# A change to a kernel

A Trainium2 kernel in raw Bass. Each change is traced through the code before it is run; then its result is given, and at the end why.

## The inputs

From the reference program:

~~~python
kernel_name = 'mk_macaron_d1_jaxref_r4_d79e43'
~~~

The reference program's inputs, by name, type and shape:

~~~text
L0_attn_x: float32 [16, 512, 256]
L0_attn_wq: float32 [256, 256]
L0_attn_w_down: float32 [256, 128]
L0_attn_wk_up: float32 [128, 256]
L0_attn_wv_up: float32 [128, 256]
L0_attn_wo: float32 [256, 256]
L0_ffn_gate_w: float32 [64, 256]
L0_ffn_gate_b: float32 [64]
L0_ffn_w1: float32 [64, 176, 256]
L0_ffn_w2: float32 [64, 256, 176]
L0_ffn_w3: float32 [64, 176, 256]
L0_ffn_ws1: float32 [352, 256]
L0_ffn_ws2: float32 [256, 352]
L0_ffn_ws3: float32 [352, 256]
~~~

## The kernel

This version passes the check below. Parts that the changes do not touch are left out, as marked.

~~~python
import concourse.bass as bass
from concourse import mybir
from contextlib import ExitStack
F32 = mybir.dt.float32
BF16 = mybir.dt.bfloat16
I32 = mybir.dt.int32
U32 = mybir.dt.uint32
ALU = mybir.AluOpType
ACT = mybir.ActivationFunctionType
AX = mybir.AxisListType
P = 128
B, T, D = 16, 512, 256
TOK = B * T
NT = T // P
DC = D // P
E, K, CAP = 64, 6, 128
I = 176
IH = I // 2
SI = 2 * I
SJ = [128, 128, SI - 256]
ROW = D + E
DUMMY = TOK
H, HD = 16, 16
EPS = 1e-5
RING = 2
def token_stats(nc, dve, x, stats, mv):
    for t in range(NT):
        nc.vector.bn_stats(stats[:, t, :], x[:, t, :])
    dve.drain()
    for t in range(NT):
        last = nc.vector.bn_aggr(mv[:, t, :], stats[:, t, :])
    return last
def token_scales(nc, pool, mv, rstd, shift, w):
    nc.gpsimd.tensor_tensor(rstd[:], mv[:, :, 1], w.eps[:], ALU.add)
    nc.gpsimd.tensor_tensor(shift[:], mv[:, :, 0], w.minus_one[:], ALU.mult)
    pool.drain()
    nc.gpsimd.tensor_tensor(rstd[:], rstd[:], w.minus_half[:], ALU.pow)
    pool.drain()
    return nc.gpsimd.tensor_tensor(shift[:], shift[:], rstd[:], ALU.mult)
def token_normalise(nc, x, rstd, shift, xn):
    for t in range(NT):
        last = nc.scalar.activation(xn[:, t, 0:D], x[:, t, :], ACT.Identity, bias=shift[:, t:t + 1],
                                    scale=rstd[:, t:t + 1])
    return last
def wait_count(eng, semaphore, count):
    if not isinstance(count, int) or count > 0:
        eng.wait_ge(semaphore, count)
def route_and_share(nc, w, dram, src, acc, tag):
    N = B
    XR = 4
    with ExitStack() as ctx:
        def sb(name, shape, dt=F32):
            return ctx.enter_context(nc.sbuf_tensor(f"{tag}_{name}", shape, dt))
        def ps(name, shape, dt=F32):
            return ctx.enter_context(nc.psum_tensor(f"{tag}_{name}", shape, dt))
        def sem(name):
            return ctx.enter_context(nc.semaphore(f"{tag}_{name}"))
# ... lines 58 to 60 left out
        row = [sb(f"row{u}", [P, NT, ROW]) for u in range(2)]
# ... lines 62 to 121 left out
        setup_done = sem("setup_done")
        def loop(eng, chunk):
            for u in range(XR):
                chunk(u, 0, u, XR)
            with eng.Fori(1, N // XR - 1) as i:
                for u in range(XR):
                    chunk(XR * i + u, i, u, XR)
            for u in range(XR):
                chunk(N - XR + u, N // XR - 1, u, XR - 1 - u)
        def later(i, u, steps):
            return i + (u + steps) // XR, (u + steps) % XR
        with nc.Block() as block:
            @block.sync
            def _(sp):
                for u in range(2):
                    sp.dma_start(x[u][:], src[u]).then_inc(x_loaded[u], 16)
                sp.dma_start(ws1T[:], dram.ws1T).then_inc(shared_loaded, 16)
                sp.dma_start(ws3T[:], dram.ws3T).then_inc(shared_loaded, 16)
                for j in range(3):
                    sp.dma_start(ws2T[0:SJ[j], j, :], dram.ws2T[j * P:j * P + SJ[j], :]).then_inc(shared_loaded, 16)
                def chunk(c, i, u, left):
                    if left >= 2:
                        to_i, to_u = later(i, u, 2)
                        wait_count(sp, acc_stored[to_u], 16 * to_i)
                        sp.dma_start(x[to_u][:], src[c + 2]).then_inc(x_loaded[to_u], 16)
                    sp.wait_ge(xn_ready, c + 1)
                    sp.wait_ge(probs_ready, c + 1)
                    sp.dma_start(dram.rows_chunks[c], row[u % 2][:]).then_inc(rows_stored[u % 2], 16)
                    sp.wait_ge(acc_ready, 2 * c + 2)
                    sp.dma_start(acc[c], x[u][:]).then_inc(acc_stored[u], 16)
                loop(sp, chunk)
                for u in range(XR):
                    sp.wait_ge(acc_stored[u], 16 * N // XR)
                for u in range(2):
                    sp.wait_ge(rows_stored[u], 16 * N // 2)
            @block.gpsimd
            def _(pool):
                def scales(c):
                    wait_count(pool, xn_ready, c)
                    pool.wait_ge(stats_ready, c + 1)
                    token_scales(nc, pool, mv, rstd, shift, w).then_inc(scales_ready, 1)
                scales(0)
                with pool.Fori(1, N) as c:
                    scales(c)
            @block.scalar
            def _(act):
                def evacuate(c):
                    for h in range(DC):
                        act.wait_ge(turned, DC * c + h + 1)
                        nc.scalar.copy(xnT[:, h, :], p_turn[:]).then_inc(xnT_ready, 1)
                def normalise(c, i, u):
                    wait_count(act, rows_stored[u % 2], 16 * (XR // 2 * i + u // 2))
                    act.wait_ge(scales_ready, c + 1)
                    token_normalise(nc, x[u], rstd, shift, row[u % 2]).then_inc(xn_ready, 1)
                normalise(0, 0, 0)
                evacuate(0)
                def write_down(c):
                    act.wait_ge(picked_ready, c + 1)
                    wait_count(act, table_added, c)
                    nc.scalar.activation(who[:, :, :, 0, :].rearrange("p t k e -> p (t k) e"),
                                         pick[:].rearrange("p t k e -> p (t k) e"), ACT.Copy, scale=w.lane[:, 0:1])
                    for t in range(NT):
                        ins = nc.scalar.activation(who[:, t, :, 1, :], pick[:, t, :, :], ACT.Copy,
                                                   scale=tile_no[:, t:t + 1])
                    ins.then_inc(who_ready, 1)
                def chunk(c, i, u, left):
                    act.wait_ge(shifted_ready, c + 1)
                    nc.scalar.activation(expd[:], shifted[:], ACT.Exp).then_inc(exp_ready, 1)
                    for j in range(3):
                        n = (u + j) % RING
                        m = SJ[j]
                        act.wait_ge(hidden_ready, 3 * c + j + 1)
                        act.wait_ge(up_ready, 3 * c + j + 1)
                        nc.scalar.activation(silu[n][0:m, :], p_up[n][0][0:m, :], ACT.Silu).then_inc(silu_ready, 1)
                        if j == 0 and left:
                            normalise(c + 1, *later(i, u, 1))
                    write_down(c)
                    if left:
                        evacuate(c + 1)
                loop(act, chunk)
            @block.vector
            def _(dve):
# ... lines 204 to 211 left out
                def statistics(c, i, u):
                    dve.wait_ge(x_loaded[u], 16 * i + 16)
                    wait_count(dve, scales_ready, c)
                    token_stats(nc, dve, x[u], stats, mv).then_inc(stats_ready, 1)
                def multiply(c, u, j):
                    n = (u + j) % RING
                    m = SJ[j]
                    dve.wait_ge(silu_ready, 3 * c + j + 1)
                    nc.vector.tensor_tensor(hidden[j][0:m, :], silu[n][0:m, :], p_up[n][1][0:m, :],
                                            ALU.mult).then_inc(hidden_ready, 1)
                def slots(c, r):
                    if r == 0:
                        wait_count(dve, table_added, c)
                    for t in range(2 * r, 2 * r + 2):
                        for k in range(K):
                            ins = nc.vector.tensor_scalar(at_slot[:, t, k, :], slot_no[:], rank[:, t, k:k + 1],
                                                          None, ALU.is_equal)
                    ins.then_inc(slots_ready, 1)
# ... lines 230 to 304 left out
            def _(pe):
                def turn(c, p, h):
                    pe.wait_ge(xn_ready, c + 1)
                    wait_count(pe, xnT_ready, DC * c + h)
                    for t in range(NT):
                        last = nc.tensor.transpose(p_turn[:, t * P:(t + 1) * P], row[p][:, t, h * P:(h + 1) * P],
                                                   w.ident[:])
                    last.then_inc(turned, 1)
# ... lines 313 to 317 left out
                def add_to_table(c):
                    pe.wait_ge(slots_ready, 2 * c + 2)
                    pe.wait_ge(who_ready, c + 1)
                    for t in range(NT):
                        for k in range(K):
                            ins = nc.tensor.matmul(p_table[:, 0:2 * E], at_slot[:, t, k, :],
                                                   who[:, t, k, :, :].rearrange("p a e -> p (a e)"),
                                                   start=False, stop=True, skip_group_check=True)
                    ins.then_inc(table_added, 1)
# ... lines 327 to 368 left out
def experts(nc, w, dram, acc, tag):
    WR = 4
    with ExitStack() as ctx:
        def sb(name, shape, dt=F32):
            return ctx.enter_context(nc.sbuf_tensor(f"{tag}_{name}", shape, dt))
        def ps(name, shape, dt=F32):
            return ctx.enter_context(nc.psum_tensor(f"{tag}_{name}", shape, dt))
        def sem(name):
            return ctx.enter_context(nc.semaphore(f"{tag}_{name}"))
# ... lines 378 to 399 left out
        with nc.Block() as block:
            @block.sync
            def _(sp):
                def load(e, q, s):
                    sp.dma_start(w13[s][:], dram.w13[e]).then_inc(weights_loaded[s], 16)
                    sp.dma_start(w2[s][:], dram.w2[e]).then_inc(weights_loaded[s], 16)
                for s in range(WR):
                    load(s, 0, s)
                with sp.Fori(1, E // WR) as q:
                    for s in range(WR):
                        sp.wait_ge(y_ready, WR * q + s - WR + 1)
                        load(WR * q + s, q, s)
            @block.gpsimd
            def _(pool):
                def gather(e, s):
                    nc.gpsimd.indirect_dma_start(
                        out=got[s][:], out_offset=None, in_=dram.rows,
                        in_offset=bass.IndirectOffsetOnAxis(ap=w.slot_token[:, e:e + 1].bitcast(U32), axis=0),
                    ).then_inc(gathered[s], 16)
                def add(e, s):
                    nc.gpsimd.indirect_dma_start(
                        out=acc, out_offset=bass.IndirectOffsetOnAxis(
                            ap=w.slot_token[:, e:e + 1].bitcast(U32), axis=0),
                        in_=y[s][:], in_offset=None, compute_op=ALU.add).then_inc(added, 16)
                pool.sem_inc(y_free, WR)
                for e in range(WR):
                    gather(e, e)
                for e in range(E):
                    pool.wait_ge(y_scaled, e + 1)
                    if e > 0:
                        pool.wait_ge(added, 16 * e)
                        pool.sem_inc(y_free, 1)
                    add(e, e % WR)
                    if e + WR < E:
                        gather(e + WR, e % WR)
                pool.wait_ge(added, 16 * E)
            @block.scalar
            def _(act):
                def silus(i):
                    for s in range(2):
                        wait_count(act, hidden_ready, 2 * i)
                        act.wait_ge(up_ready, 2 * i + s + 1)
                        nc.scalar.activation(silu[s][:], p_up[s][0:IH, 0:2, :], ACT.Silu).then_inc(silu_ready, 1)
                silus(0)
                with act.Fori(1, E // 2) as i:
                    silus(i)
            @block.vector
            def _(dve):
                def bring(e, q, s):
                    dve.wait_ge(turned, e + 1)
                    nc.vector.tensor_copy(xT[s % 2][:], p_turn[s % 2][:]).then_inc(xT_ready, 1)
                def multiply(e, q, s):
                    dve.wait_ge(silu_ready, e + 1)
                    nc.vector.tensor_tensor(hidden[s % 2][:], silu[s % 2][:], p_up[s % 2][0:IH, 2:4, :],
                                            ALU.mult).then_inc(hidden_ready, 1)
                def scale(e, q, s):
                    dve.wait_ge(y_ready, e + 1)
                    dve.wait_ge(y_free, e + 1)
                    nc.vector.tensor_scalar(y[s][:], p_y[s % 2][:], got[s][:, bass.ds(e + D, 1)], 0.5,
                                            ALU.mult, ALU.mult).then_inc(y_scaled, 1)
                pipeline(dve, bring, multiply, scale)
            @block.tensor
            def _(pe):
                def turn(e, q, s):
                    pe.wait_ge(gathered[s], 16 * q + 16)
                    for h in range(DC):
                        ins = nc.tensor.transpose(p_turn[s % 2][:, h, :], got[s][:, h * P:(h + 1) * P], w.ident[:])
                    ins.then_inc(turned, 1)
                def up(e, q, s):
                    pe.wait_ge(weights_loaded[s], 32 * q + 32)
                    pe.wait_ge(xT_ready, e + 1)
                    for g in range(4):
                        for h in range(DC):
                            ins = nc.tensor.matmul(p_up[s % 2][0:IH, g, :], w13[s][:, h, g * IH:(g + 1) * IH],
                                                   xT[s % 2][:, h, :], start=(h == 0), stop=(h == DC - 1))
                    ins.then_inc(up_ready, 1)
                def down(e, q, s):
                    pe.wait_ge(hidden_ready, e + 1)
                    for g in range(2):
                        ins = nc.tensor.matmul(p_y[s % 2][:], hidden[s % 2][:, g, :], w2[s][:, g, :],
                                               start=(g == 0), stop=(g == 1))
                    ins.then_inc(y_ready, 1)
                pipeline(pe, turn, up, down)
def pipeline(eng, first, second, third):
    first(0, 0, 0)
    first(1, 0, 1)
# ... lines 486 to 498 left out
HIGH, MIDDLE, LOW = range(3)
Q_SLOTS = [HIGH, HIGH, MIDDLE, HIGH, LOW, MIDDLE]
K_SLOTS = [HIGH, MIDDLE, HIGH, LOW, HIGH, MIDDLE]
SR = HD * len(Q_SLOTS)
MASK = 4
TOP = 3
QUADS = H // 4
HP = 32
PAGE = 64
SCALE = HD ** -0.5
SCORE_BANKS, MISC_BANKS, OUT_BANKS = 4, 2, 2
GROUPS = "ABC"
GROUP_BANKS = {"A": 4, "B": 4, "C": 2}
def score_pieces(group, n):
    if group == "A":
        return [(n, 3, 0, 512)]
    if group == "B":
        return [(n, 2, 0, 384), (n, 0, 384, 128)]
    return [(2 * n, 1, 0, 256), (2 * n + 1, 1, 256, 256)]
def banks_of(kind, quad, group):
    return [(kind, quad, group, k) for k in range(GROUP_BANKS[group])]
def quads_maxima(quads):
    return [s for g in quads for x in GROUPS for s in banks_of("S1", g, x)]
Q_TILES, K_TILES = (0, 2), (1, 3)
PROJECT = [("XT", 0), ("XT", 1), ("LAT", 0), ("Q", 0), ("K", 0), ("SWAP", 0), ("Q", 1), ("SWAP", 1), ("HIGH", 0),
           ("K", 1), ("SWAP", 2), ("HIGH", 1), ("SPLIT", 0), ("STATS", 0), ("SWAP", 3), ("SPLIT", 1), ("STATS", 1),
           ("HIGH", 2), ("STATS", 2), ("HIGH", 3), ("SPLIT", 2), ("STATS", 3), ("SPLIT", 3), ("NORM",)]
MAX_AFTER = 6
MAXIMA = (quads_maxima([0, 1]) + [("NEG", 0)] + quads_maxima([2, 3])[:MAX_AFTER] + [("MAX", 0)]
          + quads_maxima([2, 3])[MAX_AFTER:])
def quads_probs(first, last):
    steps = []
    for g in range(first, last):
        steps += banks_of("S2", g, "A")
        if g > first:
            steps += [("PV", g - 1, "C")]
        steps += banks_of("S2", g, "B") + [("PV", g, "A")]
        if g > first:
            steps += [("OUT", g - 1)]
        steps += banks_of("S2", g, "C") + [("PV", g, "B")]
    return steps + [("PV", last - 1, "C")]
OUTPUTS = (quads_probs(0, QUADS) + [("V", 0), ("OUT", QUADS - 1), ("V", 1),
                                    ("AT", 0), ("AT", 1), ("WO", 0), ("WO", 1)])
PE_TIME = {"S1": 2, "S2": 2, "PV": 9, "OUT": 9, "AT": 9, "WO": 17, "XT": 9, "LAT": 17, "Q": 17, "K": 9, "V": 9}
def spread(main, side, first, last):
    out, side, done = [], list(side), 0
    total, count, given = sum(PE_TIME.get(s[0], 0) for s in main), len(side), 0
    for step in main:
        out.append(step)
        done += PE_TIME.get(step[0], 0)
        while side and given < count * (done / total - first) / (last - first):
            out.append(side.pop(0))
            given += 1
    return out + side
def without(steps, *kinds):
    return [s for s in steps if s[0] not in kinds]
STACKS = [("STACK", g) for g in range(QUADS)]
AHEAD = STACKS + [("V", 0), ("V", 1)]
FIRST_TURN = PROJECT + AHEAD
SECOND_TURN = spread(MAXIMA, PROJECT, 0.0, 0.6) + AHEAD
def with_late_maxima(steps):
    return steps[:LATE_NEG] + [("NEG", 1)] + steps[LATE_NEG:LATE_MAX] + [("MAX", 1)] + steps[LATE_MAX:]
def with_stacks(steps):
    out = list(steps)
    for g in range(QUADS):
        at = max(out.index(("S2", g, "C", GROUP_BANKS["C"] - 1)), out.index(("SPLIT", K_TILES[g // 2])))
        if g:
            at = max(at, out.index(("STACK", g - 1)))
        out.insert(at + 1, ("STACK", g))
    return out
LATE_NEG, LATE_MAX = 1, 12
TURN = with_stacks(with_late_maxima(spread(spread(OUTPUTS, PROJECT, 0.0, 0.65), MAXIMA, 0.0, 1.0)))
TURN_WITHOUT_NORM = without(TURN, "STATS", "NORM")
NEXT_TO_LAST_TURN = with_late_maxima(spread(without(OUTPUTS, "V"), MAXIMA, 0.0, 1.0))
LAST_TURN = with_late_maxima(without(OUTPUTS, "V"))
MISC_STEPS = {"XT", "Q", "LAT", "K", "V", "OUT", "AT", "WO", "MAX"}
def count_misc(steps):
    return sum(s[0] in MISC_STEPS for s in steps)
def count_scores(steps):
    return sum(s[0] in ("S1", "S2") for s in steps)
class Places:
    def __init__(self, banks, earlier):
        self.before = [sum(number * len(range(n, uses, banks)) for uses, number in earlier) for n in range(banks)]
        self.banks, self.n = banks, 0
    def next(self):
        bank, used = self.n % self.banks, self.before[self.n % self.banks] + self.n // self.banks
        self.n += 1
        return bank, used
def attention(nc, w, dram, src, dst, tag):
    with ExitStack() as ctx:
        def sb(name, shape, dt=F32):
            return ctx.enter_context(nc.sbuf_tensor(f"{tag}_{name}", shape, dt))
        def ps(name, shape, dt=F32):
            return ctx.enter_context(nc.psum_tensor(f"{tag}_{name}", shape, dt))
        def sem(name):
            return ctx.enter_context(nc.semaphore(f"{tag}_{name}"))
        wq = sb("wq", [P, DC, D])
        w_down = sb("w_down", [P, DC, P])
        wk, wv = sb("wk", [P, D]), sb("wv", [P, D])
        wo = sb("wo", [P, DC, D])
        cos, sin = sb("cos", [P, T]), sb("sin", [P, T])
# ... lines 600 to 610 left out
        parts = [sb(f"parts{r}", [P, 3, T], BF16) for r in range(4)]
        qs = [sb(f"qs{u}", [P, H, T], BF16) for u in range(2)]
        ks = [sb(f"ks{u}", [P, H, T], BF16) for u in range(2)]
# ... lines 614 to 618 left out
        attnT = xnT
        smax = sb("smax", [P, NT, H])
        smax_rest = sb("smax_rest", [P, NT, H])
        smax_parts = [sb(f"smax_parts{n}", [P, NT, P], BF16) for n in range(2)]
        smaxT = [sb(f"smaxT{n}", [TOP * H // 2, T], BF16) for n in range(2)]
        p_score = [ps(f"p_score{n}", [P, T]) for n in range(SCORE_BANKS)]
        p_out = [ps(f"p_out{n}", [P, T]) for n in range(OUT_BANKS)]
# ... lines 626 to 629 left out
        mask_ready, mask_placed = sem("mask_ready"), sem("mask_placed")
        x_loaded = sem("x_loaded")
        residual_loaded = sem("residual_loaded")
        stats_ready, scales_ready, xn_ready = sem("stats_ready"), sem("scales_ready"), sem("xn_ready")
        rope_ready, high_ready, rest_ready = sem("rope_ready"), sem("high_ready"), sem("rest_ready")
        middle_ready, low_ready = sem("middle_ready"), sem("low_ready")
        parts_stored = [sem(f"parts_stored{r}") for r in range(4)]
        stack_loaded = [sem(f"stack_loaded{g}") for g in range(QUADS)]
        misc_ready = [sem(f"misc_ready{n}") for n in range(MISC_BANKS)]
        misc_free = [sem(f"misc_free{n}") for n in range(MISC_BANKS)]
        score_ready = [sem(f"score_ready{n}") for n in range(SCORE_BANKS)]
        score_free = [sem(f"score_free{n}") for n in range(SCORE_BANKS)]
        smax_parts_ready = sem("smax_parts_ready")
        smax_stored = [sem(f"smax_stored{e}") for e in range(2)]
        smax_loaded = [sem(f"smax_loaded{e}") for e in range(2)]
        quad_done, outT_ready = sem("quad_done"), sem("outT_ready")
        result_stored = sem("result_stored")
        def maxima(step, b, u):
            return (0, b + 1, 1 - u) if step[1] == 0 else (1, b, u)
        def places(b):
            if isinstance(b, int) and b < 0:
                earlier = [(FIRST_TURN, b + 2)]
            elif isinstance(b, int) and b == B - 1:
                earlier = [(FIRST_TURN, 1), (SECOND_TURN, 1), (TURN, B - 2), (NEXT_TO_LAST_TURN, 1)]
            else:
                earlier = [(FIRST_TURN, 1), (SECOND_TURN, 1), (TURN, b)]
            return (Places(MISC_BANKS, [(count_misc(steps), number) for steps, number in earlier]),
                    Places(SCORE_BANKS, [(count_scores(steps), number) for steps, number in earlier]))
        def turns(eng, turn):
            turn(-2, 0, FIRST_TURN, *places(-2))
            turn(-1, 1, SECOND_TURN, *places(-1))
            for b in range(2):
                turn(b, b, TURN, *places(b))
            with eng.Fori(1, B // 2 - 2) as i:
                for u in range(2):
                    turn(2 * i + u, u, TURN, *places(2 * i + u))
            turn(B - 4, 0, TURN, *places(B - 4))
            turn(B - 3, 1, TURN_WITHOUT_NORM, *places(B - 3))
            turn(B - 2, 0, NEXT_TO_LAST_TURN, *places(B - 2))
            turn(B - 1, 1, LAST_TURN, *places(B - 1))
        with nc.Block() as block:
            @block.sync
            def _(sp):
                sp.dma_start(x[:], src[0]).then_inc(x_loaded, 16)
                for to, fro in ((wq[:], dram.wq), (w_down[:], dram.w_down), (wk[:], dram.wk), (wv[:], dram.wv),
                                (wo[:], dram.wo), (cos[:], dram.cos), (sin[:], dram.sin),
                                (residual[SR:SR + MASK, :, :].rearrange("p t d -> p (t d)"), dram.mask)):
                    sp.dma_start(to, fro).then_inc(setup_loaded, 16)
                sp.wait_ge(ones_ready, 2)
                sp.wait_ge(mask_ready, 1)
                for u in range(2):
                    for row, to in enumerate((qs, ks)):
                        sp.dma_start(to[u][SR:SR + MASK, :, :],
                                     mask16[SR:SR + MASK, row, :].unsqueeze(1).to_broadcast([MASK, H, T])
                                     ).then_inc(mask_placed, 16)
                sp.dma_start(residual[:], src[0]).then_inc(residual_loaded, 16)
                def store_parts(r, j, u):
                    sp.wait_ge(low_ready, 4 * j + r + 1)
                    half = r // 2
                    sp.dma_start(dram.parts[j, r % 2, :, half * P:(half + 1) * P, :].rearrange("s p t -> p s t"),
                                 parts[r][:]).then_inc(parts_stored[r], 16)
                def stack(g, j, u):
                    heads = slice(4 * g, 4 * g + 4)
                    for kind, to, slots in ((0, qs, Q_SLOTS), (1, ks, K_SLOTS)):
                        sp.wait_ge(parts_stored[2 * (g // 2) + kind], 16 * j + 16)
                        for s, part in enumerate(slots):
                            sp.dma_start(to[u][s:SR:len(slots), heads, :],
                                         dram.parts[j, kind, part, 4 * g * HD:(4 * g + 4) * HD, :]
                                         .rearrange("(h d) t -> d h t", d=HD)).then_inc(stack_loaded[g], 16)
                def turn(b, u, steps, misc, scores):
                    n, j = b + 1, b + 2
                    last_scores = {}
                    for step in steps:
                        if step[0] in MISC_STEPS:
                            m, used = misc.next()
                        if step[0] in ("S1", "S2"):
                            place = scores.next()
                            if step[0] == "S2":
                                last_scores[step[1]] = place
                        if step == ("XT", 1) and ("STATS", 0) in steps:
                            sp.wait_ge(misc_free[m], used + 1)
                            sp.dma_start(x[:], src[j + 1]).then_inc(x_loaded, 16)
                        if step[0] == "SPLIT":
                            store_parts(step[1], j, u)
                        elif step[0] == "STACK":
                            if step[1] in last_scores:
                                bank, used = last_scores[step[1]]
                                sp.wait_ge(score_ready[bank], used + 1)
                            stack(step[1], j, u)
                        elif step[0] == "MAX":
                            e, of, parity = maxima(step, b, u)
                            sp.wait_ge(misc_free[m], used + 1)
                            sp.dma_start(dram.smax[parity, e], smaxT[e][:]).then_inc(smax_stored[e], 16)
                            sp.wait_ge(smax_stored[e], 16 * of + 16)
                            sp.dma_start(qs[parity][SR + MASK:SR + MASK + TOP, e * H // 2:(e + 1) * H // 2, :],
                                         dram.smax[parity, e].rearrange("(s h) t -> s h t", s=TOP)
                                         ).then_inc(smax_loaded[e], 16)
                        elif step == ("WO", 1):
                            sp.wait_ge(misc_free[m], used + 1)
                            sp.dma_start(dst[b], residual[:]).then_inc(result_stored, 16)
                            if steps is not LAST_TURN:
                                sp.wait_ge(result_stored, 16 * b + 16)
                                sp.dma_start(residual[:], src[b + 1]).then_inc(residual_loaded, 16)
                turns(sp, turn)
                sp.wait_ge(result_stored, 16 * B)
            @block.gpsimd
            def _(pool):
                def scales(n):
                    wait_count(pool, xn_ready, n)
                    pool.wait_ge(stats_ready, n + 1)
                    token_scales(nc, pool, mv, rstd, shift, w).then_inc(scales_ready, 1)
                def turn(b, u, steps, misc, scores):
                    n, j = b + 1, b + 2
                    for step in steps:
                        if step[0] == "SWAP":
                            r = step[1]
                            pool.wait_ge(pairs_ready, 4 * j + r + 1)
                            nc.gpsimd.tensor_tensor(swapped[r % 2][:], swapped[r % 2][:], sin[:], ALU.mult)
                            nc.gpsimd.tensor_tensor(qk[r][:], qk[r][:], cos[:], ALU.mult)
                            pool.drain()
                            nc.gpsimd.tensor_tensor(qk[r][:], qk[r][:], swapped[r % 2][:], ALU.add
                                                    ).then_inc(rope_ready, 1)
                        elif step[0] == "HIGH":
                            r = step[1]
                            pool.wait_ge(high_ready, 4 * j + r + 1)
                            nc.gpsimd.tensor_tensor(qk[r][:], qk[r][:], parts[r][:, HIGH, :],
                                                    ALU.subtract).then_inc(rest_ready, 1)
                        elif step[0] == "SPLIT":
                            r = step[1]
                            pool.wait_ge(middle_ready, 4 * j + r + 1)
                            nc.gpsimd.tensor_tensor(parts[r][:, LOW, :], qk[r][:], parts[r][:, MIDDLE, :],
                                                    ALU.subtract).then_inc(low_ready, 1)
                        elif step == ("STATS", NT - 1):
                            scales(j + 1)
                scales(0)
                for u in range(2):
                    pool.drain()
                    nc.gpsimd.memset(ks[u][SR:SR + MASK + TOP, :, :], 1.0).then_inc(ones_ready, 1)
                pool.drain()
                turns(pool, turn)
            @block.scalar
            def _(act):
                def normalise(n):
                    act.wait_ge(scales_ready, n + 1)
                    token_normalise(nc, x, rstd, shift, x).then_inc(xn_ready, 1)
                def turn(b, u, steps, misc, scores):
                    n, j = b + 1, b + 2
                    def bank():
                        m, used = misc.next()
                        return m, used + 1
                    for step in steps:
# ... lines 781 to 789 left out
                        elif kind == "PV" and step[2] == "C":
                            act.wait_ge(quad_done, QUADS * b + step[1] + 1)
                            nc.scalar.copy(outT[step[1] % OUT_BANKS][:], p_out[step[1] % OUT_BANKS][:]
                                           ).then_inc(outT_ready, 1)
# ... lines 794 to 797 left out
                        elif kind in ("Q", "K"):
                            r = (Q_TILES if kind == "Q" else K_TILES)[step[1]]
                            m, use = bank()
                            wait_count(act, low_ready, 4 * j)
                            act.wait_ge(misc_ready[m], use)
                            nc.scalar.copy(qk[r][:], p_misc[m][:]).then_inc(misc_free[m], 1)
# ... lines 804 to 807 left out
                        elif kind == "V":
# ... lines 809 to 812 left out
                            for s in range(2):
                                ins = nc.scalar.copy(v[u][:, 2 * step[1] + s, :, 0:HD],
                                                     p_misc[m][:, s * D:(s + 1) * D].rearrange("p (h d) -> p h d", d=HD))
                            ins.then_inc(misc_free[m], 1)
                        elif kind == "AT":
                            m, use = bank()
                            act.wait_ge(misc_ready[m], use)
                            nc.scalar.copy(attnT[:, step[1], :], p_misc[m][:]).then_inc(misc_free[m], 1)
                        elif kind == "MAX":
                            m, use = bank()
                            e, of, _ = maxima(step, b, u)
                            wait_count(act, smax_stored[e], 16 * of)
                            act.wait_ge(misc_ready[m], use)
                            nc.scalar.copy(smaxT[e][:], p_misc[m][0:TOP * H // 2, 0:T // 2].bitcast(BF16)
                                           ).then_inc(misc_free[m], 1)
                        elif kind in MISC_STEPS:
                            misc.next()
                        if kind == "HIGH":
                            r = step[1]
                            wait_count(act, parts_stored[r], 16 * j)
                            act.wait_ge(rope_ready, 4 * j + r + 1)
                            nc.scalar.copy(parts[r][:, HIGH, :], qk[r][:]).then_inc(high_ready, 1)
                        elif kind == "SPLIT":
                            r = step[1]
                            act.wait_ge(rest_ready, 4 * j + r + 1)
                            nc.scalar.copy(parts[r][:, MIDDLE, :], qk[r][:]).then_inc(middle_ready, 1)
                        elif kind == "NORM":
                            normalise(j + 1)
                normalise(0)
                turns(act, turn)
            @block.vector
            def _(dve):
                swap_pairs = [i ^ 1 for i in range(32)]
                def statistics(n, t):
                    if t == 0:
                        dve.wait_ge(x_loaded, 16 * n + 16)
                        wait_count(dve, scales_ready, n)
                    nc.vector.bn_stats(stats[:, t, :], x[:, t, :])
                    if t == NT - 1:
                        dve.drain()
                        for k in range(NT):
                            ins = nc.vector.bn_aggr(mv[:, k, :], stats[:, k, :])
                        ins.then_inc(stats_ready, 1)
                def turn(b, u, steps, misc, scores):
                    n, j = b + 1, b + 2
                    written = []
                    for step in steps:
# ... lines 860 to 878 left out
                        elif kind == "SWAP":
# ... lines 880 to 883 left out
                            nc.vector.tensor_copy(wait_here[:], ident16[:, 0:1])
                            nc.vector.stream_shuffle(swapped[r % 2][:], qk[r][:], swap_pairs).then_inc(pairs_ready, 1)
                        elif kind == "STATS":
                            statistics(j + 1, step[1])
# ... lines 888 to 939 left out
            def _(pe):
                pe.wait_ge(setup_loaded, 16 * 8)
                def turn(b, u, steps, misc, scores):
                    n, j = b + 1, b + 2
                    def take_misc():
                        m, used = misc.next()
                        wait_count(pe, misc_free[m], used)
                        freed[step] = m, used + 1
                        return m
                    def wait_read(of):
                        pe.wait_ge(misc_free[freed[of][0]], freed[of][1])
                    def take_score():
                        s, used = scores.next()
                        wait_count(pe, score_free[s], used)
                        return s
                    freed = {}
                    for step in steps:
                        kind = step[0]
                        if kind == "S1":
                            _, g, group, k = step
                            if (group, k) == ("A", 0):
                                pe.wait_ge(stack_loaded[g], 192 * n + 192)
                                if steps is SECOND_TURN and g == 0:
                                    pe.wait_ge(mask_placed, 16 * 4)
                            s = take_score()
                            for h, t, at, length in score_pieces(group, k):
                                ins = nc.tensor.matmul(p_score[s][:, at:at + length],
                                                       qs[1 - u][0:SR + MASK, 4 * g + h, t * P:(t + 1) * P],
                                                       ks[1 - u][0:SR + MASK, 4 * g + h, 0:length],
                                                       start=True, stop=True)
                            ins.then_inc(score_ready[s], 1)
                        elif kind == "S2":
                            _, g, group, k = step
                            if group == "A" and k == 0 and g % 2 == 0:
                                pe.wait_ge(smax_loaded[g // 2], 16 * b + 16)
                            s = take_score()
                            for h, back, at, length in score_pieces(group, k):
                                t = NT - 1 - back
                                ins = nc.tensor.matmul(p_score[s][:, at:at + length],
                                                       ks[u][0:SR + MASK + TOP, 4 * g + h, t * P:(t + 1) * P],
                                                       qs[u][0:SR + MASK + TOP, 4 * g + h, t * P:T],
                                                       start=True, stop=True)
                            ins.then_inc(score_ready[s], 1)
                            freed[g, group] = s, scores.before[s] + (scores.n - 1) // SCORE_BANKS + 1
                        elif kind == "PV":
                            g, group = step[1:]
                            pe.wait_ge(score_free[freed[step[1:]][0]], freed[step[1:]][1])
                            for piece in range(2 if group == "B" else 1):
                                for h in range(4):
                                    k = {"A": h, "B": 4 + h, "C": 8 + h // 2}[group]
                                    of = score_pieces(group, h // 2 if group == "C" else h)
                                    _, back, at, length = of[h % 2 if group == "C" else piece]
                                    t = NT - 1 - back
                                    ins = nc.tensor.matmul(p_out[g % OUT_BANKS][h * HP:(h + 1) * HP, t * P:T],
# ... lines 994 to 998 left out
                        elif kind == "OUT":
                            g = step[1]
                            pe.wait_ge(outT_ready, QUADS * b + g + 1)
                            m = take_misc()
                            for t in range(NT):
# ... lines 1004 to 1025 left out
                        elif kind == "MAX":
                            m = take_misc()
                            e, of, _ = maxima(step, b, u)
                            pe.wait_ge(smax_parts_ready, 2 * of + e + 1)
                            for t in range(NT):
                                ins = nc.tensor.transpose(p_misc[m][:, t * P // 2:(t + 1) * P // 2].bitcast(BF16),
# ... lines 1032 to 1066 left out
def load_resident(nc, ctx, dram):
    def sb(name, shape, dt=F32):
        return ctx.enter_context(nc.sbuf_tensor(name, shape, dt))
# ... lines 1070 to 1084 left out
    w.before = sb("before", [P, P], BF16)
# ... lines 1086 to 1089 left out
    loaded = ctx.enter_context(nc.semaphore("resident_loaded"))
    wrote = ctx.enter_context(nc.semaphore("dummy_rows_written"))
    zeroed = ctx.enter_context(nc.semaphore("zeroed"))
    blank = sb("blank", [P, ROW])
    with nc.Block() as block:
        @block.sync
        def _(sp):
            n = 0
            for dst, src in ((w.gateT, dram.gateT), (w.gate_b, dram.gate_b), (w.ident, dram.ident), (w.small, dram.small),
                             (iota_slot_f, dram.iota_slot), (w.iota_expert, dram.iota_expert), (before_f, dram.before)):
                sp.dma_start(dst[:], src).then_inc(loaded, 16)
                n += 16
            sp.wait_ge(zeroed, 1)
            sp.dma_start(dram.rows[DUMMY:DUMMY + P, :], blank[:]).then_inc(wrote, 16)
            for a in dram.accs:
                sp.dma_start(a[DUMMY:DUMMY + P, :], blank[:, 0:D]).then_inc(wrote, 16)
            sp.wait_ge(loaded, n)
            sp.wait_ge(wrote, 16 * (1 + len(dram.accs)))
        @block.vector
        def _(dve):
            nc.vector.memset(blank[:], 0.0)
            nc.vector.memset(w.ones[:], 1.0)
            nc.vector.memset(w.minus_half[:], -0.5)
            nc.vector.memset(w.minus_one[:], -1.0)
            nc.vector.memset(w.eps[:], EPS)
            nc.vector.memset(w.tiles_per_chunk[:], float(NT))
            nc.vector.memset(w.ones_row[:], 1.0)
            dve.drain()
            dve.sem_inc(zeroed, 1)
            dve.wait_ge(loaded, 16 * 7)
            nc.vector.tensor_copy(w.before[:], before_f[:])
            nc.vector.tensor_copy(w.iota_slot[:], iota_slot_f[:])
# ... lines 1122 to 1124 left out
def program(nc, dram):
    with ExitStack() as ctx:
        w = load_resident(nc, ctx, dram)
        route_and_share(nc, w, dram, dram.x_chunks, dram.acc1_chunks, "f1")
        experts(nc, w, dram, dram.accs[0], "e1")
        attention(nc, w, dram, dram.acc1_chunks, dram.mid, "a")
        route_and_share(nc, w, dram, dram.mid, dram.out_chunks, "f2")
        experts(nc, w, dram, dram.out_rows, "e2")
def kernel(**inputs):
# ... lines 1134 to 1138 left out
    def put(name, a):
        a = np.ascontiguousarray(a)
        arrays[name] = a
        return nc.dram_tensor(name, a.shape, mybir.dt.from_np(a.dtype), kind="ExternalInput").ap()
    def halves(a):
        return a.reshape(2, P, -1).transpose(1, 0, 2)
    g = {k.removeprefix("L0_"): np.asarray(v) for k, v in inputs.items()}
    dram = Dram()
    chunked = "(c t p) d -> c p t d"
    dram.x_chunks = put("x_in", g["attn_x"].reshape(TOK, D)).rearrange(chunked, p=P, t=NT)
    dram.gateT = put("gateT_in", halves(g["ffn_gate_w"].T))
    dram.gate_b = put("gate_b_in", np.broadcast_to(g["ffn_gate_b"], (P, E)))
    dram.ws1T = put("ws1T_in", halves(g["ffn_ws1"].T))
    dram.ws3T = put("ws3T_in", halves(g["ffn_ws3"].T))
    dram.ws2T = put("ws2T_in", g["ffn_ws2"].T)
    w13 = np.concatenate([g["ffn_w1"], g["ffn_w3"]], axis=1)
    dram.w13 = put("w13_in", w13.transpose(0, 2, 1).reshape(E, DC, P, SI).transpose(0, 2, 1, 3))
    dram.w2 = put("w2_in", g["ffn_w2"].transpose(0, 2, 1).reshape(E, 2, IH, D).transpose(0, 2, 1, 3))
    lanes = np.arange(P, dtype=np.float32)
    dram.ident = put("ident_in", np.eye(P, dtype=np.float32))
    dram.before = put("before_in", np.triu(np.ones((P, P), np.float32), 1))
    dram.iota_slot = put("iota_slot_in", np.broadcast_to(lanes, (P, CAP)))
    dram.iota_expert = put("iota_expert_in", np.broadcast_to(lanes[:E], (P, E)))
    small = np.zeros((P, 8), np.float32)
    small[:, 0] = lanes
    small[:, 1] = DUMMY + P + lanes
    small[:, 4:8] = 1 + np.arange(NT) - NT
    dram.small = put("small_in", small)
    def scratch(name, shape, dt=F32):
        return nc.dram_tensor(name, shape, dt, kind="Internal").ap()
    dram.rows = scratch("rows", [TOK + P, ROW])
    dram.accs = [scratch(f"acc{n}", [TOK + P, D]) for n in range(1)]
    dram.rows_chunks = dram.rows[0:TOK, :].rearrange(chunked, p=P, t=NT)
    dram.acc1_chunks = dram.accs[0][0:TOK, :].rearrange(chunked, p=P, t=NT)
    dram.mid = scratch("mid", [TOK, D]).rearrange(chunked, p=P, t=NT)
    dram.wq = put("wq_in", halves(g["attn_wq"]))
    dram.w_down = put("w_down_in", halves(g["attn_w_down"]))
    dram.wk = put("wk_in", g["attn_wk_up"])
    dram.wv = put("wv_in", g["attn_wv_up"])
    dram.wo = put("wo_in", halves(g["attn_wo"]))
    inv = 1.0 / 10000.0 ** (np.arange(0, HD, 2, dtype=np.float32) / HD)
    angle = np.outer(np.arange(T, dtype=np.float32), inv)
    dram.cos = put("cos_in", np.tile(np.repeat(np.cos(angle).T, 2, axis=0), (P // HD, 1)).astype(np.float32))
    signed = np.stack([-np.sin(angle).T, np.sin(angle).T], axis=1).reshape(HD, T)
    dram.sin = put("sin_in", np.tile(signed, (P // HD, 1)).astype(np.float32))
    mask = np.zeros((MASK, 2 * T), np.float32)
    for t in range(NT):
        mask[t, t * P:t * P + PAGE] = 1
        mask[t, T + t * P + PAGE:T + (t + 1) * P] = -2.0 ** 60
    dram.mask = put("mask_in", mask)
    dram.parts = scratch("parts", [B, 2, 3, D, T], BF16)
    dram.smax = scratch("smax", [2, 2, TOP * H // 2, T], BF16)
    out = nc.dram_tensor("out", (TOK + P, D), F32, kind="ExternalOutput").ap()
    dram.out_rows = out
    dram.out_chunks = out[0:TOK, :].rearrange(chunked, p=P, t=NT)
    dram.accs.append(dram.out_rows)
    program(nc, dram)
    got = run_bass_kernel_spmd(nc, [arrays], core_ids=[0])
    return got.results[0]["out"][0:TOK].reshape(B, T, D)
~~~

## The check

Each version is built for the chip and then run in the instruction-level simulator with its race detector on. The run must end, and the outputs must be finite and agree with the reference within bounds. A version can fail by a data race, a semaphore race, a deadlock, NaN or inf, wrong values, a read of memory that it has not written, or a refusal by the build. The simulator fills memory that was never written with NaN and refuses most reads of bytes that still belong to an earlier tile. The race detector takes semaphore waits and drains, with what follows from them, as order. Queue order serves between TensorE's matmuls and transposes, except in the row-tile case below; on another engine it does not order a compute instruction's write after an earlier compute instruction's read, whatever the distance. It also counts as data races, when nothing orders them, two engines on one PSUM bank and 32-partition quadrant, reads included; two matmuls from different row tiles of one tiling mode into one bank and quadrant; and two Pool instructions in which different Q7 cores both read or both write the same 16 partitions, the cores being counted from each operand's start partition. A wait on an engine's compute instruction covers its earlier compute instructions. Most reads of SBUF or PSUM bytes last written under another tensor's name are refused, padding included.

## Change 1, to the kernel above

~~~diff
--- before.py
+++ after.py
@@ -633,14 +633,12 @@
         stats_ready, scales_ready, xn_ready = sem("stats_ready"), sem("scales_ready"), sem("xn_ready")
         rope_ready, high_ready, rest_ready = sem("rope_ready"), sem("high_ready"), sem("rest_ready")
         middle_ready, low_ready = sem("middle_ready"), sem("low_ready")
-        parts_stored = [sem(f"parts_stored{r}") for r in range(4)]
         stack_loaded = [sem(f"stack_loaded{g}") for g in range(QUADS)]
         misc_ready = [sem(f"misc_ready{n}") for n in range(MISC_BANKS)]
         misc_free = [sem(f"misc_free{n}") for n in range(MISC_BANKS)]
         score_ready = [sem(f"score_ready{n}") for n in range(SCORE_BANKS)]
         score_free = [sem(f"score_free{n}") for n in range(SCORE_BANKS)]
         smax_parts_ready = sem("smax_parts_ready")
-        smax_stored = [sem(f"smax_stored{e}") for e in range(2)]
         smax_loaded = [sem(f"smax_loaded{e}") for e in range(2)]
         quad_done, outT_ready = sem("quad_done"), sem("outT_ready")
         result_stored = sem("result_stored")
@@ -658,12 +656,8 @@
         def turns(eng, turn):
             turn(-2, 0, FIRST_TURN, *places(-2))
             turn(-1, 1, SECOND_TURN, *places(-1))
-            for b in range(2):
-                turn(b, b, TURN, *places(b))
-            with eng.Fori(1, B // 2 - 2) as i:
-                for u in range(2):
-                    turn(2 * i + u, u, TURN, *places(2 * i + u))
-            turn(B - 4, 0, TURN, *places(B - 4))
+            for b in range(B - 3):
+                turn(b, b % 2, TURN, *places(b))
             turn(B - 3, 1, TURN_WITHOUT_NORM, *places(B - 3))
             turn(B - 2, 0, NEXT_TO_LAST_TURN, *places(B - 2))
             turn(B - 1, 1, LAST_TURN, *places(B - 1))
@@ -683,19 +677,13 @@
                                      mask16[SR:SR + MASK, row, :].unsqueeze(1).to_broadcast([MASK, H, T])
                                      ).then_inc(mask_placed, 16)
                 sp.dma_start(residual[:], src[0]).then_inc(residual_loaded, 16)
-                def store_parts(r, j, u):
-                    sp.wait_ge(low_ready, 4 * j + r + 1)
-                    half = r // 2
-                    sp.dma_start(dram.parts[j, r % 2, :, half * P:(half + 1) * P, :].rearrange("s p t -> p s t"),
-                                 parts[r][:]).then_inc(parts_stored[r], 16)
                 def stack(g, j, u):
-                    heads = slice(4 * g, 4 * g + 4)
-                    for kind, to, slots in ((0, qs, Q_SLOTS), (1, ks, K_SLOTS)):
-                        sp.wait_ge(parts_stored[2 * (g // 2) + kind], 16 * j + 16)
+                    half, rows = g // 2, slice(g % 2 * HD * 4, g % 2 * HD * 4 + HD * 4)
+                    sp.wait_ge(low_ready, 4 * j + K_TILES[half] + 1)
+                    for r, to, slots in ((Q_TILES[half], qs, Q_SLOTS), (K_TILES[half], ks, K_SLOTS)):
                         for s, part in enumerate(slots):
-                            sp.dma_start(to[u][s:SR:len(slots), heads, :],
-                                         dram.parts[j, kind, part, 4 * g * HD:(4 * g + 4) * HD, :]
-                                         .rearrange("(h d) t -> d h t", d=HD)).then_inc(stack_loaded[g], 16)
+                            sp.dma_start(to[u][s:SR:len(slots), 4 * g:4 * g + 4, :],
+                                         parts[r][rows, part, :]).then_inc(stack_loaded[g], 16)
                 def turn(b, u, steps, misc, scores):
                     n, j = b + 1, b + 2
                     last_scores = {}
@@ -709,9 +697,7 @@
                         if step == ("XT", 1) and ("STATS", 0) in steps:
                             sp.wait_ge(misc_free[m], used + 1)
                             sp.dma_start(x[:], src[j + 1]).then_inc(x_loaded, 16)
-                        if step[0] == "SPLIT":
-                            store_parts(step[1], j, u)
-                        elif step[0] == "STACK":
+                        if step[0] == "STACK":
                             if step[1] in last_scores:
                                 bank, used = last_scores[step[1]]
                                 sp.wait_ge(score_ready[bank], used + 1)
@@ -719,11 +705,11 @@
                         elif step[0] == "MAX":
                             e, of, parity = maxima(step, b, u)
                             sp.wait_ge(misc_free[m], used + 1)
-                            sp.dma_start(dram.smax[parity, e], smaxT[e][:]).then_inc(smax_stored[e], 16)
-                            sp.wait_ge(smax_stored[e], 16 * of + 16)
-                            sp.dma_start(qs[parity][SR + MASK:SR + MASK + TOP, e * H // 2:(e + 1) * H // 2, :],
-                                         dram.smax[parity, e].rearrange("(s h) t -> s h t", s=TOP)
-                                         ).then_inc(smax_loaded[e], 16)
+                            for part in range(TOP):
+                                row, heads = SR + MASK + part, slice(e * H // 2, (e + 1) * H // 2)
+                                sp.dma_start(qs[parity][row:row + 1, heads, :],
+                                             smaxT[e][part * H // 2:(part + 1) * H // 2, :]
+                                             ).then_inc(smax_loaded[e], 16)
                         elif step == ("WO", 1):
                             sp.wait_ge(misc_free[m], used + 1)
                             sp.dma_start(dst[b], residual[:]).then_inc(result_stored, 16)
@@ -821,7 +807,7 @@
                         elif kind == "MAX":
                             m, use = bank()
                             e, of, _ = maxima(step, b, u)
-                            wait_count(act, smax_stored[e], 16 * of)
+                            wait_count(act, smax_loaded[e], 48 * of)
                             act.wait_ge(misc_ready[m], use)
                             nc.scalar.copy(smaxT[e][:], p_misc[m][0:TOP * H // 2, 0:T // 2].bitcast(BF16)
                                            ).then_inc(misc_free[m], 1)
@@ -829,7 +815,8 @@
                             misc.next()
                         if kind == "HIGH":
                             r = step[1]
-                            wait_count(act, parts_stored[r], 16 * j)
+                            for g in range(r // 2 * 2, r // 2 * 2 + 2):
+                                wait_count(act, stack_loaded[g], 192 * j)
                             act.wait_ge(rope_ready, 4 * j + r + 1)
                             nc.scalar.copy(parts[r][:, HIGH, :], qk[r][:]).then_inc(high_ready, 1)
                         elif kind == "SPLIT":
@@ -842,7 +829,7 @@
                 turns(act, turn)
             @block.vector
             def _(dve):
-                swap_pairs = [i ^ 1 for i in range(32)]
+                swap_pairs = [i ^ 4 for i in range(32)]
                 def statistics(n, t):
                     if t == 0:
                         dve.wait_ge(x_loaded, 16 * n + 16)
@@ -971,7 +958,7 @@
                         elif kind == "S2":
                             _, g, group, k = step
                             if group == "A" and k == 0 and g % 2 == 0:
-                                pe.wait_ge(smax_loaded[g // 2], 16 * b + 16)
+                                pe.wait_ge(smax_loaded[g // 2], 48 * b + 48)
                             s = take_score()
                             for h, back, at, length in score_pieces(group, k):
                                 t = NT - 1 - back
@@ -1171,23 +1158,23 @@
     dram.rows_chunks = dram.rows[0:TOK, :].rearrange(chunked, p=P, t=NT)
     dram.acc1_chunks = dram.accs[0][0:TOK, :].rearrange(chunked, p=P, t=NT)
     dram.mid = scratch("mid", [TOK, D]).rearrange(chunked, p=P, t=NT)
-    dram.wq = put("wq_in", halves(g["attn_wq"]))
+    def heads_inside(a):
+        return a.reshape(-1, QUADS, 4, HD).transpose(0, 1, 3, 2).reshape(-1, D)
+    dram.wq = put("wq_in", halves(heads_inside(g["attn_wq"])))
     dram.w_down = put("w_down_in", halves(g["attn_w_down"]))
-    dram.wk = put("wk_in", g["attn_wk_up"])
+    dram.wk = put("wk_in", heads_inside(g["attn_wk_up"]))
     dram.wv = put("wv_in", g["attn_wv_up"])
     dram.wo = put("wo_in", halves(g["attn_wo"]))
     inv = 1.0 / 10000.0 ** (np.arange(0, HD, 2, dtype=np.float32) / HD)
     angle = np.outer(np.arange(T, dtype=np.float32), inv)
-    dram.cos = put("cos_in", np.tile(np.repeat(np.cos(angle).T, 2, axis=0), (P // HD, 1)).astype(np.float32))
+    dram.cos = put("cos_in", np.tile(np.repeat(np.cos(angle).T, 8, axis=0), (2, 1)).astype(np.float32))
     signed = np.stack([-np.sin(angle).T, np.sin(angle).T], axis=1).reshape(HD, T)
-    dram.sin = put("sin_in", np.tile(signed, (P // HD, 1)).astype(np.float32))
+    dram.sin = put("sin_in", np.tile(np.repeat(signed, 4, axis=0), (2, 1)).astype(np.float32))
     mask = np.zeros((MASK, 2 * T), np.float32)
     for t in range(NT):
         mask[t, t * P:t * P + PAGE] = 1
         mask[t, T + t * P + PAGE:T + (t + 1) * P] = -2.0 ** 60
     dram.mask = put("mask_in", mask)
-    dram.parts = scratch("parts", [B, 2, 3, D, T], BF16)
-    dram.smax = scratch("smax", [2, 2, TOP * H // 2, T], BF16)
     out = nc.dram_tensor("out", (TOK + P, D), F32, kind="ExternalOutput").ap()
     dram.out_rows = out
     dram.out_chunks = out[0:TOK, :].rearrange(chunked, p=P, t=NT)
~~~

### Trace

1. Hunks in order.
- Semaphores `parts_stored[0..3]` and `smax_stored[0..1]` go.
- `turns`: the `Fori` over pairs becomes a Python loop over b = 0..12.
- `store_parts` goes; `stack` copies `parts[r]` (SBUF) straight into `qs`/`ks`, after one `low_ready` wait.
- SPLIT on SP becomes a no-op.
- MAX on SP: the DRAM bounce becomes three DMAs from `smaxT[e]` into single rows 100..102 of `qs`, 48 counts per use.
- ScalarE MAX waits on `smax_loaded`, 48 each; ScalarE HIGH waits on two `stack_loaded` at `192 * j`.
- `swap_pairs` becomes `i ^ 4`.
- PE S2 waits at `48 * b + 48`.
- Host: `wq`, `wk` columns and `cos`, `sin` rows reordered; two DRAM scratches removed.

2. Unrolled turns. The old order was b = 0, 1, then i = 1..5 giving 2..11, then 12. `range(B - 3)` gives 0..12 with parity `b % 2`. `places(b)` for integers 0..12 takes the last branch, `(TURN, b)`, as it already did for 0, 1 and 12. `src[j + 1]` at b = 12 is src[15], in bounds. The sequence is identical.

3. Head layout. `heads_inside` reshapes columns to (quad, head, d), swaps to (quad, d, head), so column = 64·quad + 4·d + h. Tile r holds two quads in 128 partitions. In `stack`, g = 0 takes rows 0:64, g = 1 rows 64:128, g = 2 rows 0:64 of tile 2 or 3. Row 4d + h runs to destination partition d of the stepped slice, head 4g + h: destination [16, 4, 512] in order (d, h, t), source [64, 512] in order (4d + h, t). Both have 32768 elements and the same order. Slots: `s:SR:6` with SR = 96 gives 16 partitions, as before. Values land where the bounce placed them.

4. RoPE. The partner of d is d ^ 1, hence partition ^ 4, which stays inside a 32 block for `stream_shuffle`. `cos(angle).T` is [8, 512]; repeated 8 gives rows d = 2p, 2p+1 times 4 heads = 64 rows; tiled 2 gives 128. `signed` is [16, 512]; repeated 4 gives 64, tiled 128, with −sin on even d. Even d gets q·cos − partner·sin. Consistent for q and k; `wv` and `wo` keep their layout, and V, PV and OUT use no reordered tensor.

5. Is every part of `parts` ready when stacked? `sp.wait_ge(low_ready, 4 * j + K_TILES[half] + 1)` waits at 4j + 2 for half 0 and 4j + 4 for half 1. GpSimd increments in SPLIT order 0,1,2,3, so tiles 0,1 or 0..3 have LOW. LOW waited `middle_ready`, which follows `rest_ready`, which follows `high_ready`; so HIGH and MIDDLE are complete too. Closed by that chain.

6. Removed waits: SP's four `low_ready` waits (tile 0's is covered by tile 1's), the `parts_stored` read-after-write waits for DRAM, ScalarE's overwrite wait, and the two `smax_stored` waits. The overwrite of `parts[r]` HIGH now waits `stack_loaded[g] >= 192 * j` for both quads of the half. One stack is 2 × 6 DMAs × 16 = 192. Turn −2 (j = 0): no wait. Turn −1 (j = 1): 192, one complete stack. b = 5 (j = 7): 1344, stacks 0..6. b = 13 (j = 15): 2880. Can stack j's own increments satisfy the count early? Stack j is issued only after `low_ready` for j, which follows HIGH j. So the threshold needs every earlier DMA. MIDDLE follows on ScalarE after that wait, and LOW follows through `middle_ready`. The overwrite is ordered.

7. Could these new waits form a cycle? HIGH of turn b waits on STACK steps of turn b−1. Each such STACK waits on S2 and SPLIT steps already placed earlier in its list: `with_stacks` inserts after both. FIRST_TURN and SECOND_TURN put STACKS after PROJECT. The added edge points to an earlier position, and SP takes the same list in order. No cycle through the printed edges.

8. `qs[u]`/`ks[u]` overwrite: in TURN the stack still waits for the last S2 of its quad through `score_ready`; S1 reads of that buffer lie in turn b−1, earlier on TensorE. In SECOND_TURN the stack writes buffer 1 while S1 reads buffer 0. Can PE's wait `192 * n + 192` be met by mixed stacks? For b = 0 it is 384, stacks 0 and 1; stack 2 can start only after HIGH waited 384. Exact, and stricter than the old order.

9. Maxima path. `smaxT[e]` is [24, 512]; `part * H // 2` gives 0, 8, 16, each eight rows into [1, 8, 512], part-major like the old `(s h) t`. Rows are 96 + 4 + 0..2. SP waits `misc_free[m]` after ScalarE's copy, so the source is ready. For e = 0, SECOND_TURN has of = 0, no wait; turn 0 has of = 1, 48; turn 5 has of = 6, 288. For e = 1, turn 0 has of = 0 and turn 15 has 720. PE: S2 of turn 0 needs 48 for each e; turn 15 needs 768. The next e = 0 load of turn b comes after that turn's PE MAX transposes, and S2 (0, A, 0) stands ahead of them. For e = 1 the next load is a turn later. Thus all three DMAs must have landed at each threshold.

10. Old rows in `qs[parity]`: the previous S2 reads for the same heads are on TensorE before the MAX transposes whose copy frees the misc bank, so SP is ordered after them. S1 reads only up to row 100 and does not overlap rows 100..102.

11. Operand legality. DMA takes partitions from dim 0; the sources are plain partition ranges of SBUF, the destinations partition ranges with a step (already used) or one row. No access steps partitions in a later dim; that is exactly avoided by leaving the source [64, 512]. The two sides differ in rank: [16, 4, 512] against [64, 512], and [1, 8, 512] against [8, 512]. Would the builder object? The Trainium skill's DMA page chooses the engine count from each access pattern's own slowest non-unit dim, dividing both sizes, so each side has its own pattern: k = 16 for stacks, 8 for the maxima. It states no equal-rank rule. Still an unproved point, since the other copies match shapes. dtypes are BF16 on both sides, so no cast. Descriptors are 1 KiB runs, far below 65,535 per engine.

12. Left-out lines in the PE, ScalarE and DVE `turn` bodies could name the removed semaphores; the printed users are all converted. The scratch DRAM names have no remaining printed use. The removed bounce needed no end-of-block wait: PE consumes every `stack_loaded` and `smax_loaded` count.

13. Weighing: no fault follows from the printed lines. The riskiest new access is the SBUF-to-SBUF read of `parts[r]`, closed by `wait_count(act, stack_loaded[g], 192 * j)`. The residual doubt is the differing rank of the DMA sides. The forecast is a pass, with a build refusal as the chief alternative.

Verdict before the run: it passes the check (chance of passing: 80 in 100).

### Result

The version passed the check. It also gave the right result on a Trainium2 chip.

## Why change 1 passed

A near version failed with a semaphore race:

~~~text
SemaphoreRace: PE (I-8580) waits for semaphore $190 a_smax_loaded0 >= 16, which can be met by SP (I-4196) (incremented it to 16) and also by SP (I-4198) (incremented it to 48): on hardware the wait may pass after either.
~~~

From that version to this one (the hunks that bear on the fault; 8 others are left out):

~~~diff
--- before.py
+++ after.py
@@ -641,5 +640,4 @@
         score_free = [sem(f"score_free{n}") for n in range(SCORE_BANKS)]
         smax_parts_ready = sem("smax_parts_ready")
-        smax_stored = [sem(f"smax_stored{e}") for e in range(2)]
         smax_loaded = [sem(f"smax_loaded{e}") for e in range(2)]
         quad_done, outT_ready = sem("quad_done"), sem("outT_ready")
@@ -720,6 +706,9 @@
                             e, of, parity = maxima(step, b, u)
                             sp.wait_ge(misc_free[m], used + 1)
-                            for q in range(TOP):
-                                sp.dma_start(qs[parity][SR + MASK + q:SR + MASK + q + 1, e * H // 2:(e + 1) * H // 2, :], smaxT[e][8*q:8*q+8, :]).then_inc(smax_loaded[e], 16)
+                            for part in range(TOP):
+                                row, heads = SR + MASK + part, slice(e * H // 2, (e + 1) * H // 2)
+                                sp.dma_start(qs[parity][row:row + 1, heads, :],
+                                             smaxT[e][part * H // 2:(part + 1) * H // 2, :]
+                                             ).then_inc(smax_loaded[e], 16)
                         elif step == ("WO", 1):
                             sp.wait_ge(misc_free[m], used + 1)
@@ -819,5 +808,5 @@
                             m, use = bank()
                             e, of, _ = maxima(step, b, u)
-                            wait_count(act, smax_stored[e], 16 * of)
+                            wait_count(act, smax_loaded[e], 48 * of)
                             act.wait_ge(misc_ready[m], use)
                             nc.scalar.copy(smaxT[e][:], p_misc[m][0:TOP * H // 2, 0:T // 2].bitcast(BF16)
@@ -969,5 +959,5 @@
                             _, g, group, k = step
                             if group == "A" and k == 0 and g % 2 == 0:
-                                pe.wait_ge(smax_loaded[g // 2], 16 * b + 16)
+                                pe.wait_ge(smax_loaded[g // 2], 48 * b + 48)
                             s = take_score()
                             for h, back, at, length in score_pieces(group, k):
~~~

The easiest place to break is the maxima load. One wait of `smax_loaded[e]` now stands for three DMAs, one each for rows 100, 101 and 102 of `qs[parity]`.

The near version already issued three, each `.then_inc(smax_loaded[e], 16)`, but TensorE kept `16 * b + 16`. At b = 0 that is 16. The message says it can be met by I-4196 (to 16) and by I-4198 (to 48); these are likely the first and third row copies of `smax_loaded[0]`. TensorE could then read maxima rows that had not landed. The message shows the rule: a wait is a race when it can be met with an increment that it did not count and that is ordered neither after the wait nor after the increments it counted. The Trainium skill's DMA page agrees: DMAs in flight on one semaphore can fill its count before one of them has landed.

Here `pe.wait_ge(smax_loaded[g // 2], 48 * b + 48)` asks for the whole batch: 48 at b = 0, 768 at b = 15. `wait_count(act, smax_loaded[e], 48 * of)` stops ScalarE rewriting `smaxT[e]`, and so the next batch, until earlier batches have landed.

The near version's ScalarE waited on `smax_stored[e]`, which no printed line there increments. For e = 0 in turn 0 it needs 16, so it would likely hang (not run). The passing version has no such wait.

The trace in hindsight. The forecast was right. Step 9 decided it: it recounted 48 per batch on TensorE and ScalarE and showed that all three row copies must land before each threshold. Step 13 ranked the `parts[r]` read as riskiest, while the near run broke at `smax_loaded`; step 9 had closed that place. The pass in simulator and on chip settles step 11's doubt over [16, 4, 512] against [64, 512] and [1, 8, 512] against [8, 512], and step 12's over left-out lines that might still use removed semaphores. Steps 3 and 4 on head order and rotation are borne out by the right result.

To carry over. When one DMA is split into several on the same semaphore with no order between them, check that every wait on it counts the whole batch (here 48, not 16), that the next batch cannot start before that count, and that no wait remains on a semaphore whose increments went.
